# A change to a kernel

A Trainium2 kernel in Tile. Each change is traced through the code before it is run; then its result is given, and at the end why.

## The inputs

From the reference program:

~~~python
kernel_name = 'mk_macaron_d1_jaxref_r8_0ca6c4'
~~~

The reference program's inputs, by name, type and shape:

~~~text
L0_attn_x: float32 [8, 512, 128]
L0_attn_Wq: float32 [128, 128]
L0_attn_bq: float32 [128]
L0_attn_Wk: float32 [128, 128]
L0_attn_bk: float32 [128]
L0_attn_Wv: float32 [128, 128]
L0_attn_bv: float32 [128]
L0_attn_gamma: float32 [128]
L0_attn_beta: float32 [128]
L0_ffn_ln_gamma: float32 [128]
L0_ffn_ln_beta: float32 [128]
L0_ffn_router_w: float32 [8, 128]
L0_ffn_gate_up_w: float32 [8, 768, 128]
L0_ffn_down_w: float32 [8, 128, 384]
L0_ffn_shared_gate_up_w: float32 [256, 128]
L0_ffn_shared_down_w: float32 [128, 128]
~~~

## The kernel

This version passes the check below. Lines that stand in the diff are not repeated here, as marked.

~~~python
from contextlib import ExitStack
import concourse.bass as bass
import concourse.tile as tile
from concourse import mybir
from concourse.masks import make_identity
from concourse._compat import with_exitstack
F32 = mybir.dt.float32
F16 = mybir.dt.float16
U32 = mybir.dt.uint32
I32 = mybir.dt.int32
AF = mybir.ActivationFunctionType
ALU = mybir.AluOpType
AX = mybir.AxisListType
P = 128
H = 128
NB = 8
W = 4
NE = 8
NF = 3
FF = NF * P
EW = 3 * FF
TOPK = 32
EPS = 1e-5
NEG_SLOPE = 0.01
TINY = 2.0**-126
TAKEN = -3.0e38
NG = 2
GB = NB // NG
GW = GB * W
GT = GW * P
# ... lines 31 to 39 stand in the diff
    tc: tile.TileContext,
    x: bass.AP,
    wqkvT: bass.AP,
    bqk: bass.AP,
    bv: bass.AP,
    attn_gamma: bass.AP,
    attn_beta: bass.AP,
    ffn_gb: bass.AP,
    router_wT: bass.AP,
    expert_w: bass.AP,
    sh_gate_upT: bass.AP,
    sh_downT: bass.AP,
    out: bass.AP,
):
    nc = tc.nc
    x_t = x.rearrange("b (w p) h -> b p w h", p=P)
    out_t = out.rearrange("b (w p) h -> b p w h", p=P)
    const = ctx.enter_context(tc.tile_pool(name="const", bufs=1))
    wts = ctx.enter_context(tc.tile_pool(name="wts", bufs=1))
    xpool = ctx.enter_context(tc.tile_pool(name="xpool", bufs=NB))
    grp = ctx.enter_context(tc.tile_pool(name="grp", bufs=2))
    one = ctx.enter_context(tc.tile_pool(name="one", bufs=1))
    front = ctx.enter_context(tc.tile_pool(name="front", bufs=GB))
    attn = ctx.enter_context(tc.tile_pool(name="attn", bufs=GB))
    work = ctx.enter_context(tc.tile_pool(name="work", bufs=2))
    small = ctx.enter_context(tc.tile_pool(name="small", bufs=2 * GB))
    hid = ctx.enter_context(tc.tile_pool(name="hid", bufs=3))
    gat = ctx.enter_context(tc.tile_pool(name="gat", bufs=4))
    ps_gu = ctx.enter_context(tc.tile_pool(name="ps_gu", bufs=3, space=bass.MemoryType.PSUM))
    ps_t = ctx.enter_context(tc.tile_pool(name="ps_t", bufs=1, space=bass.MemoryType.PSUM))
    ps_y = ctx.enter_context(tc.tile_pool(name="ps_y", bufs=1, space=bass.MemoryType.PSUM))
    ps_m = ctx.enter_context(tc.tile_pool(name="ps_m", bufs=3, space=bass.MemoryType.PSUM))
    dram = ctx.enter_context(tc.tile_pool(name="dram", bufs=1, space=bass.MemoryType.DRAM))
    xs = [xpool.tile([P, W, H], F32, tag="x", name=f"x_{b}") for b in range(NB)]
    for b in range(GB):
        nc.sync.dma_start(xs[b], x_t[b])
    gb = const.tile([P, 2], F32, tag="gb", name="gb")
    nc.sync.dma_start(gb, ffn_gb)
    rwT = const.tile([P, NE], F32, tag="rwT", name="rwT")
    nc.sync.dma_start(rwT, router_wT)
    gus = wts.tile([P, 2, P], F32, tag="gus", name="gu_sh")
    nc.sync.dma_start(gus, sh_gate_upT.rearrange("h (c f) -> h c f", f=P))
    dns = wts.tile([P, H], F32, tag="dns", name="dn_sh")
    nc.sync.dma_start(dns, sh_downT)
    for b in range(GB, NB):
        nc.sync.dma_start(xs[b], x_t[b])
    ew = wts.tile([P, NE * EW], F32, tag="ew", name="ew")
    for e in range(NE):
        nc.sync.dma_start(ew[:, e * EW : (e + 1) * EW], expert_w[e])
    wqkv = const.tile([P, 3, H], F32, tag="wqkv", name="wqkv")
    nc.sync.dma_start(wqkv, wqkvT.rearrange("t h o -> h t o"))
    bqk_sb = const.tile([P, 2], F32, tag="bqk", name="bqk_sb")
    nc.sync.dma_start(bqk_sb, bqk)
    bv_sb = const.tile([P, 1, H], F32, tag="bv", name="bv_sb")
    nc.sync.dma_start(bv_sb[:, 0, :], bv.to_broadcast([P, H]))
    ga_sb = const.tile([P, 1, H], F32, tag="ga", name="ga_sb")
    nc.sync.dma_start(ga_sb[:, 0, :], attn_gamma.to_broadcast([P, H]))
    be_sb = const.tile([P, 1, H], F32, tag="be", name="be_sb")
    nc.sync.dma_start(be_sb[:, 0, :], attn_beta.to_broadcast([P, H]))
    ident = const.tile([P, P], F32, tag="ident", name="ident")
    make_identity(nc, ident)
    mhalf = const.tile([P, GW], F32, tag="mhalf", name="mhalf")
    nc.gpsimd.memset(mhalf, -0.5)
    ones = const.tile([P, P], F32, tag="ones", name="ones")
    nc.gpsimd.memset(ones, 1.0)
    before = const.tile([P, P], F32, tag="before", name="before")
    nc.gpsimd.memset(before, 1.0)
    nc.gpsimd.affine_select(
        before, before, [[1, P]], ALU.is_gt, 0.0, base=0, channel_multiplier=-1
    )
    tri = const.tile([P, NE, NE], F32, tag="tri", name="tri")
    nc.gpsimd.memset(tri, 1.0)
    nc.gpsimd.affine_select(
        tri, tri, [[1, NE], [-1, NE]], ALU.is_ge, 0.0, base=0, channel_multiplier=0
    )
    zero = const.tile([1, H], F32, tag="zero", name="zero")
    nc.gpsimd.memset(zero, 0.0)
    def iota(name, shape, pattern, base=0, channel_multiplier=0, dtype=F32):
        t = const.tile(shape, dtype, tag=name, name=name)
        nc.gpsimd.iota(
            t, pattern, base=base, channel_multiplier=channel_multiplier,
            allow_small_or_imprecise_dtypes=True,
        )
        return t
    rev8 = iota("rev8", [P, 1, NE], [[0, 1], [-1, NE]], base=NE)
    lane = iota("lane", [P, 1, P], [[0, 1], [1, P]])
    tno = iota("tno", [P, 1, NTP], [[0, 1], [1, NTP]])
    fills = iota("fills", [P, 1, GW], [[0, 1], [P, GW]])
    toks = const.tile([P, 2, GW, 1], F16, tag="toks", name="toks")
    for k in range(2):
        sign = 1 - 2 * k
        nc.gpsimd.iota(
            toks[:, k], [[sign * P, GW], [0, 1]], base=sign, channel_multiplier=sign,
            allow_small_or_imprecise_dtypes=True,
        )
    spare = iota("spare", [P, NTP], [[P, NTP]], base=1 + 2 * GT, channel_multiplier=1)
    PAD = GW // 2
    csum = []
    for i in range(2):
        t = const.tile([P, PAD + GW, NE], F32, tag=f"cs{i}", name=f"csum_{i}")
        nc.gpsimd.memset(t[:, 0:PAD, :], 0.0)
        csum.append(t)
    def stats(src, name):
        st = small.tile([P, W, 6], F32, tag="st", name=f"st{name}")
        mv = small.tile([P, W, 2], F32, tag="mv", name=f"mv{name}")
        for w in range(W):
            nc.vector.bn_stats(st[:, w, :], src[:, w, :])
        for w in range(W):
            nc.vector.bn_aggr(mv[:, w, :], st[:, w, :])
        return mv
    def scales(mv, name, factor=1.0, eps=EPS):
        ve = small.tile([P, W], F32, tag="ve", name=f"ve{name}")
        nc.gpsimd.tensor_scalar(ve, mv[:, :, 1], factor, eps, ALU.mult, ALU.add)
        rstd = small.tile([P, W], F32, tag="rstd", name=f"rstd{name}")
        nc.gpsimd.tensor_tensor(rstd, ve, mhalf[:, 0:W], ALU.pow)
        return rstd
    def shifts(mv, rstd, name):
        nb = small.tile([P, W], F32, tag="nb", name=f"nb{name}")
        nc.vector.scalar_tensor_tensor(nb, mv[:, :, 0], -1.0, rstd, ALU.mult, ALU.mult)
        return nb
    def normalize(dst, src, mv, rstd):
        for w in range(W):
            nc.vector.tensor_scalar(
                dst[:, w, :], src[:, w, :], mv[:, w, 0:1], rstd[:, w : w + 1],
                ALU.subtract, ALU.mult,
            )
    def normalize_act(dst, src, rstd, nb):
        for w in range(W):
            nc.scalar.activation(
                dst[:, w, :], src[:, w, :], AF.Identity,
                bias=nb[:, w : w + 1], scale=rstd[:, w : w + 1],
            )
    def transposed(src, name, n=W):
        tp = ps_m.tile([P, W, P], F32, tag="m", name=name)
        for w in range(n):
            nc.tensor.transpose(tp[:, w, :], src[:, w, :], ident)
        return tp
    routed = {}
    class Routing:
        pass
    def begin(key, g):
        r = routed[key, g] = Routing()
        r.rows = dram.tile([1 + GT, H], F32, tag=f"n{key}{g}", name=f"rows_{key}_{g}")
# ... lines 183 to 230 stand in the diff
        full = [P, GW, NE]
        def big(tag):
            return one.tile(full, F32, tag=tag, name=f"{tag}_{key}_{g}")
        def col(tag):
            return one.tile([P, GW, 1], F32, tag=tag, name=f"{tag}_{key}_{g}")
        mx, sm, m0, m1, i0 = (col(t) for t in ("mx", "sm", "m0", "m1", "i0"))
        pr, eq, o0, o1 = (big(t) for t in ("pr", "eq", "o0", "o1"))
        nc.vector.tensor_reduce(mx[:, :, 0], lgs, AX.X, ALU.max)
        nc.vector.tensor_tensor(pr, lgs, mx.to_broadcast(full), ALU.subtract)
        nc.scalar.activation(pr, pr, AF.Exp)
        nc.vector.tensor_reduce(sm[:, :, 0], pr, AX.X, ALU.add)
# ... lines 242 to 248 stand in the diff
            nc.vector.tensor_tensor(eq, eq, rev8.to_broadcast(full), ALU.mult)
            nc.vector.tensor_reduce(i0[:, :, 0], eq, AX.X, ALU.max)
            nc.vector.tensor_tensor(
                o, rev8.to_broadcast(full), i0.to_broadcast(full), ALU.is_equal
# ... lines 253 to 261 stand in the diff
        nc.vector.tensor_copy(a[:, PAD:, :], own)
        step = 1
        while step < GW:
            nc.vector.tensor_tensor(
                c[:, PAD:, :], a[:, PAD:, :], a[:, PAD - step : PAD + GW - step, :], ALU.add
            )
            a, c = c, a
            step *= 2
        rank = ps_m.tile([P, W, P], F32, tag="m", name=f"rank_{key}_{g}")
        rank = rank.rearrange("p a b -> p (a b)")[:, 0 : (GW + 1) * NE]
# ... lines 272 to 278 stand in the diff
        nc.vector.tensor_tensor(
            cmp, cnt.to_broadcast([P, NE, GW]), fills.to_broadcast([P, NE, GW]), ALU.is_gt
        )
        tiles = one.tile([P, 1, NE], F32, tag="tiles", name=f"tiles_{key}_{g}")
        nc.vector.tensor_reduce(tiles[:, 0, :], cmp, AX.X, ALU.add)
        upto = one.tile([P, NE, NE], F32, tag="upto", name=f"upto_{key}_{g}")
        nc.vector.tensor_tensor(upto, tri, tiles.to_broadcast([P, NE, NE]), ALU.mult)
        end = one.tile([P, 1, NE], F32, tag="end", name=f"end_{key}_{g}")
        nc.vector.tensor_reduce(end[:, 0, :], upto, AX.X, ALU.add)
# ... lines 288 to 294 stand in the diff
        for k, o in ((0, o0), (1, o1)):
            nc.vector.tensor_tensor(eq, o, at, ALU.mult)
            nc.vector.tensor_reduce(posf[:, k, :], eq, AX.X, ALU.add)
        pos = one.tile([P, 2 * GW, 1], U32, tag="pos", name=f"pos_{key}_{g}")
        nc.vector.tensor_copy(pos[:, :, 0], posf.rearrange("p k w -> p (k w)"))
        lo = one.tile([P, 2 * GW, 1], U32, tag="lo", name=f"lo_{key}_{g}")
# ... lines 301 to 307 stand in the diff
            ALU.is_equal,
        )
# ... lines 310 to 316 stand in the diff
        for q in range(0, 2 * GW, part):
            lanes = work.tile([P, part, P], F16, tag="lanes", name=f"lanes_{key}_{g}_{q}")
            nc.vector.tensor_tensor(
                lanes, lane.to_broadcast([P, part, P]),
                lo[:, q : q + part, :].to_broadcast([P, part, P]), ALU.is_equal,
            )
            for j in range(part):
                i = q + j
# ... lines 325 to 331 stand in the diff
        nc.vector.scalar_tensor_tensor(r.src, signed, -1.0, signed, ALU.mult, ALU.max)
        whose = one.tile([P, NTP, NE], F32, tag="whose", name=f"whose_{key}_{g}")
        nc.vector.tensor_tensor(
            whose, end.to_broadcast([P, NTP, NE]),
            tno.rearrange("p o t -> p t o").to_broadcast([P, NTP, NE]), ALU.is_le,
        )
        ex = one.tile([P, NTP], F32, tag="ex", name=f"ex_{key}_{g}")
        nc.vector.tensor_reduce(ex, whose, AX.X, ALU.add)
        r.off = grp.tile([P, NTP], I32, tag="off", name=f"off_{key}_{g}")
        nc.vector.tensor_scalar(r.off, ex, float(NE - 1), float(EW), ALU.min, ALU.mult)
        second = one.tile([P, NTP], F32, tag="second", name=f"second_{key}_{g}")
        nc.vector.tensor_scalar(second, signed, 0.0, float(GT), ALU.is_lt, ALU.mult)
        r.dst = grp.tile([P, NTP], U32, tag="dst", name=f"dst_{key}_{g}")
        nc.vector.tensor_tensor(second, second, r.src, ALU.add)
        nobody = one.tile([P, NTP], F32, tag="nobody", name=f"nobody_{key}_{g}")
        nc.vector.scalar_tensor_tensor(nobody, signed, 0.0, spare, ALU.is_equal, ALU.mult)
        nc.vector.tensor_tensor(r.dst, second, nobody, ALU.add)
        th = col("th")
        nc.vector.tensor_tensor(th, m0, m1, ALU.subtract)
        nc.scalar.activation(th, th, AF.Tanh, scale=0.5)
# ... lines 352 to 457 stand in the diff
                nc.vector.scalar_tensor_tensor(
# ... lines 459 to 498 stand in the diff
            m8 = small.tile([P, W, 8], F32, tag="am8", name=f"am8_{b}_{r}")
            for w in range(W):
                nc.vector.max(m8[:, w, :], src[:, w, :])
# ... lines 502 to 594 stand in the diff
    from concourse.bass_utils import run_bass_kernel_spmd
    a = {k: np.asarray(v) for k, v in inputs.items()}
    down = a["L0_ffn_down_w"].transpose(0, 2, 1).reshape(NE, NF, P, H).transpose(0, 2, 1, 3)
    arrays = {
        "x": a["L0_attn_x"],
        "wqkvT": np.stack([a["L0_attn_Wq"].T, a["L0_attn_Wk"].T, a["L0_attn_Wv"].T]),
        "bqk": np.stack([a["L0_attn_bq"], a["L0_attn_bk"]], axis=1),
        "bv": a["L0_attn_bv"][None],
        "attn_gamma": a["L0_attn_gamma"][None],
        "attn_beta": a["L0_attn_beta"][None],
        "ffn_gb": np.stack([a["L0_ffn_ln_gamma"], a["L0_ffn_ln_beta"]], axis=1),
        "router_wT": a["L0_ffn_router_w"].T,
        "expert_w": np.concatenate(
            [a["L0_ffn_gate_up_w"].transpose(0, 2, 1), down.reshape(NE, P, NF * H)], axis=2
        ),
        "sh_gate_upT": a["L0_ffn_shared_gate_up_w"].T,
        "sh_downT": a["L0_ffn_shared_down_w"].T,
    }
    arrays = {f"in_{k}": np.ascontiguousarray(v) for k, v in arrays.items()}
    nc = bacc.Bacc("TRN2", target_bir_lowering=False, num_devices=1)
    args = [
        nc.dram_tensor(k, v.shape, mybir.dt.from_np(v.dtype), kind="ExternalInput").ap()
        for k, v in arrays.items()
    ]
    out = nc.dram_tensor("out_x", a["L0_attn_x"].shape, F32, kind="ExternalOutput").ap()
    with tile.TileContext(nc) as tc:
        kernel_body(tc, *args, out)
    r = run_bass_kernel_spmd(nc, [arrays], core_ids=[0])
    return r.results[0]["out_x"]
~~~

## The check

Each version is built for the chip and then run in the instruction-level simulator with its race detector on. The run must end, and the outputs must be finite and agree with the reference within bounds. A version can fail by a data race, a semaphore race, a deadlock, NaN or inf, wrong values, a read of memory that it has not written, or a refusal by the build. The simulator fills memory that was never written with NaN and refuses most reads of bytes that still belong to an earlier tile. Tile gives a tile its slot at its first write; tiles of one tag take their slots in the order in which the code first writes them, while other ready work may be reordered; a deadlock over slots is found when the kernel is built.

## Change 1, to the kernel above

~~~diff
--- before.py
+++ after.py
@@ -31,9 +31,12 @@
 NT = 2 * GT // P + NE - 1
 NTP = (NT + 3) // 4 * 4
 CH = 4
-LAG = 0
-EACH = 3
-LEAD = 0
+LAG = 4
+LEAST = 1.5
+HEAD = 1.0
+AHEAD = 12
+LAST = 5
+BUDGET = (2.5, 4.2, 4.2, 2.5)
 @with_exitstack
 def kernel_body(
     ctx: ExitStack,
@@ -183,48 +186,52 @@
         r.ys = dram.tile([1 + 2 * GT + NTP * P, H], F32, tag=f"y{key}{g}", name=f"ys_{key}_{g}")
         nc.sync.dma_start(r.rows[0:1, :], zero)
         r.lgs = grp.tile([P, GW, NE], F32, tag="lgs", name=f"lgs_{key}_{g}")
-        r.nT = {}
-    def norm(key, b, on_act):
+        r.nT, r.yg = {}, {}
+    def norm(key, b):
         g, i = divmod(b, GB)
         r = routed[key, g]
         xb = xs[b]
         nm = f"_{key}_{b}"
         mv = stats(xb, nm)
-        yield
+        yield 1.3
         rstd = scales(mv, nm, 1.0 + EPS, EPS * EPS)
-        n = front.tile([P, W, H], F32, tag="n1", name=f"n1_{key}_{b}")
-        if on_act:
-            normalize_act(n, xb, rstd, shifts(mv, rstd, nm))
-        else:
-            normalize(n, xb, mv, rstd)
+        yield 0.2
+        nb = shifts(mv, rstd, nm)
+        n = work.tile([P, W, H], F32, tag="n1", name=f"n1_{key}_{b}")
+        normalize_act(n, xb, rstd, nb)
         rows_t = r.rows[1 : 1 + GT, :].rearrange("(b w p) h -> b p w h", p=P, w=W)
         nc.sync.dma_start(rows_t[i], n)
-        yield
+        yield 0.4
         tp = transposed(n, f"nTp_{key}_{b}")
+        yield 0.2
         nT = r.nT[b] = front.tile([P, W, P], F32, tag="nT", name=f"nT_{key}_{b}")
         nc.scalar.activation(nT, tp, AF.Identity, bias=gb[:, 1:2], scale=gb[:, 0:1])
-        yield
+        yield 0.2
         lg = ps_m.tile([P, W, P], F32, tag="m", name=f"lg_{key}_{b}")
         for w in range(W):
             nc.tensor.matmul(lg[:, w, 0:NE], nT[:, w, :], rwT, start=True, stop=True)
+        yield 0.4
         nc.vector.tensor_copy(r.lgs[:, i * W : (i + 1) * W, :], lg[:, :, 0:NE])
-        yield
+        yield 0.3
     def shared(key, b):
         g = b // GB
         xb, nT = xs[b], routed[key, g].nT[b]
-        pg = ps_gu.tile([P, W, P], F32, tag="gu", name=f"pgs_{key}_{b}")
+        pg = ps_m.tile([P, W, P], F32, tag="m", name=f"pgs_{key}_{b}")
         nc.tensor.matmul(pg, gus[:, 0, :], nT, start=True, stop=True)
-        pu = ps_gu.tile([P, W, P], F32, tag="gu", name=f"pus_{key}_{b}")
-        nc.tensor.matmul(pu, gus[:, 1, :], nT, start=True, stop=True)
+        yield 0.6
         s = work.tile([P, W, P], F32, tag="ss", name=f"ss_{key}_{b}")
         nc.scalar.activation(s, pg, AF.Silu)
+        pu = ps_m.tile([P, W, P], F32, tag="m", name=f"pus_{key}_{b}")
+        nc.tensor.matmul(pu, gus[:, 1, :], nT, start=True, stop=True)
+        yield 0.6
         nc.vector.tensor_tensor(s, pu, s, ALU.mult)
-        yield
+        yield 0.7
         ysh = ps_m.tile([P, W, H], F32, tag="m", name=f"ysh_{key}_{b}")
         for w in range(W):
             nc.tensor.matmul(ysh[:, w, :], s[:, w, :], dns, start=True, stop=True)
+        yield 0.6
         nc.vector.tensor_tensor(xb, ysh, xb, ALU.add)
-        yield
+        yield 0.7
     def route(key, g):
         r = routed[key, g]
         lgs = r.lgs
@@ -242,7 +249,7 @@
         nc.vector.reciprocal(sm, sm)
         nc.vector.tensor_tensor(pr, pr, sm.to_broadcast(full), ALU.mult)
         nc.vector.scalar_tensor_tensor(pr, pr, TINY, pr, ALU.is_ge, ALU.mult)
-        yield
+        yield 0.9
         def first(o, m):
             nc.vector.tensor_reduce(m[:, :, 0], pr, AX.X, ALU.max)
             nc.vector.tensor_tensor(eq, pr, m.to_broadcast(full), ALU.is_equal)
@@ -253,9 +260,9 @@
             )
         first(o0, m0)
         nc.vector.scalar_tensor_tensor(pr, o0, -4.0, pr, ALU.mult, ALU.add)
-        yield
+        yield 1.9
         first(o1, m1)
-        yield
+        yield 1.6
         a, c = csum
         own = big("own")
         nc.vector.tensor_tensor(own, o0, o1, ALU.add)
@@ -272,7 +279,7 @@
         rank = rank.rearrange("p (w e) -> p w e", e=NE)
         nc.tensor.matmul(rank, ones, a[:, PAD - 1 :, :], start=True, stop=False)
         nc.tensor.matmul(rank[:, 0:GW, :], before, own, start=False, stop=True)
-        yield
+        yield 3.0
         cmp = one.tile([P, NE, GW], F32, tag="cmp", name=f"cmp_{key}_{g}")
         cnt = one.tile([P, NE, 1], F32, tag="cnt", name=f"cnt_{key}_{g}")
         nc.vector.tensor_copy(cnt[:, :, 0], rank[:, GW, :])
@@ -288,7 +295,7 @@
         base = one.tile([P, 1, NE], F32, tag="base", name=f"base_{key}_{g}")
         nc.vector.tensor_tensor(base, end, tiles, ALU.subtract)
         nc.vector.tensor_scalar(base, base, float(P), None, ALU.mult)
-        yield
+        yield 1.9
         at = big("at")
         nc.vector.tensor_tensor(at, rank[:, 0:GW, :], base.to_broadcast(full), ALU.add)
         posf = one.tile([P, 2, GW], F32, tag="posf", name=f"posf_{key}_{g}")
@@ -301,7 +308,7 @@
         nc.vector.tensor_scalar(lo, pos, P - 1, None, ALU.bitwise_and)
         hi = one.tile([P, 2 * GW, 1], U32, tag="hi", name=f"hi_{key}_{g}")
         nc.vector.tensor_scalar(hi, pos, 7, None, ALU.logical_shift_right)
-        yield
+        yield 2.2
         hot = one.tile([P, 2 * GW, NTP], F16, tag="hot", name=f"hot_{key}_{g}")
         nc.vector.tensor_tensor(
             hot, tno.to_broadcast([P, 2 * GW, NTP]), hi.to_broadcast([P, 2 * GW, NTP]),
@@ -310,7 +317,7 @@
         for k in range(2):
             h = hot[:, k * GW : (k + 1) * GW, :]
             nc.vector.tensor_tensor(h, h, toks[:, k].to_broadcast([P, GW, NTP]), ALU.mult)
-        yield
+        yield 2.8
         inv = ps_m.tile([P, W, P], F32, tag="m", name=f"inv_{key}_{g}")
         inv = inv.rearrange("p a b -> p (a b)")[:, 0:NTP]
         part = 8
@@ -325,7 +332,7 @@
                 nc.tensor.matmul(
                     inv, lanes[:, j, :], hot[:, i, :], start=(i == 0), stop=(i == 2 * GW - 1)
                 )
-            yield
+            yield 1.3
         r.src = grp.tile([P, NTP], U32, tag="src", name=f"src_{key}_{g}")
         signed = one.tile([P, NTP], F32, tag="signed", name=f"signed_{key}_{g}")
         nc.vector.tensor_copy(signed, inv)
@@ -352,106 +359,91 @@
         r.gates = grp.tile([P, 2, GW], F32, tag="gates", name=f"gates_{key}_{g}")
         nc.vector.tensor_scalar(r.gates[:, 0, :], th[:, :, 0], 0.25, 0.25, ALU.mult, ALU.add)
         nc.vector.tensor_scalar(r.gates[:, 1, :], th[:, :, 0], -0.25, 0.25, ALU.mult, ALU.add)
-        yield
-    def experts(key, g):
-        r = routed[key, g]
-        r.written, r.group = [], f"ys_{key}_{g}"
-        got, offs, hs, ys = {}, {}, {}, {}
-        def fetch(c):
+        yield 1.3
+    class Experts:
+        def __init__(self, key, g):
+            self.r, self.nm = routed[key, g], f"{key}_{g}"
+            self.got, self.offs, self.hs, self.ps, self.ys = {}, {}, {}, {}, {}
+            self.group = f"ys_{key}_{g}"
+        def fetch(self, t):
+            c, j = divmod(t, CH)
+            if j == 0:
+                self.got[c] = gat.tile([P, CH, H], F32, tag="xg", name=f"xg_{self.nm}_{c}")
+            nc.gpsimd.indirect_dma_start(
+                self.got[c][:, j, :], None, self.r.rows,
+                bass.IndirectOffsetOnAxis(ap=self.r.src[:, t : t + 1], axis=0),
+            )
+        def turn(self, c):
             n = min(CH, NT - c * CH)
-            xg = gat.tile([P, CH, H], F32, tag="xg", name=f"xg_{key}_{g}_{c}")
-            for j in range(n):
-                t = c * CH + j
-                nc.gpsimd.indirect_dma_start(
-                    xg[:, j, :], None, r.rows,
-                    bass.IndirectOffsetOnAxis(ap=r.src[:, t : t + 1], axis=0),
-                )
-            got[c] = xg, n
-        def turn(c):
-            xg, n = got[c]
-            tp = transposed(xg, f"xTp_{key}_{g}_{c}", n)
-            xT = gat.tile([P, CH, P], F32, tag="xT", name=f"xT_{key}_{g}_{c}")
+            tp = transposed(self.got[c], f"xTp_{self.nm}_{c}", n)
+            xT = gat.tile([P, CH, P], F32, tag="xT", name=f"xT_{self.nm}_{c}")
             nc.scalar.activation(
                 xT[:, 0:n, :], tp[:, 0:n, :], AF.Identity, bias=gb[:, 1:2], scale=gb[:, 0:1]
             )
             _, vals = nc.values_load_multi_w_load_instructions(
-                r.off[0:1, c * CH : c * CH + CH], engines=[mybir.EngineType.PE],
+                self.r.off[0:1, c * CH : c * CH + CH], engines=[mybir.EngineType.PE],
                 min_val=0, max_val=(NE - 1) * EW,
                 skip_runtime_bounds_check_because="clamped to the last expert's offset",
             )
             for j in range(n):
-                offs[c * CH + j] = vals[j]
-            got[c] = xT, n
-        def up(t):
-            xT = got[t // CH][0][:, t % CH, :]
-            o = offs[t]
-            pg = ps_gu.tile([P, FF], F32, tag="gu", name=f"pg_{key}_{g}_{t}")
+                self.offs[c * CH + j] = vals[j]
+            self.got[c] = xT
+        def up(self, t):
+            xT = self.got[t // CH][:, t % CH, :]
+            o = self.offs[t]
+            pg = ps_gu.tile([P, FF], F32, tag="gu", name=f"pg_{self.nm}_{t}")
             nc.tensor.matmul(pg, xT, ew[:, bass.ds(o, FF)], start=True, stop=True)
-            pu = ps_gu.tile([P, FF], F32, tag="gu", name=f"pu_{key}_{g}_{t}")
+            pu = ps_gu.tile([P, FF], F32, tag="gu", name=f"pu_{self.nm}_{t}")
             nc.tensor.matmul(pu, xT, ew[:, bass.ds(o + FF, FF)], start=True, stop=True)
-            s = hid.tile([P, NF, P], F32, tag="s", name=f"s_{key}_{g}_{t}")
-            sf = s.rearrange("p f t -> p (f t)")
-            nc.scalar.activation(sf, pg, AF.Silu)
-            nc.vector.tensor_tensor(sf, pu, sf, ALU.mult)
-            hs[t] = s
-        def flip(t):
-            s = hs[t]
-            tp = ps_t.tile([P, NF, P], F32, tag="t", name=f"hTp_{key}_{g}_{t}")
+            s = hid.tile([P, NF, P], F32, tag="s", name=f"s_{self.nm}_{t}")
+            nc.scalar.activation(s.rearrange("p f t -> p (f t)"), pg, AF.Silu)
+            self.hs[t], self.ps[t] = s, pu
+        def mult(self, t):
+            sf = self.hs[t].rearrange("p f t -> p (f t)")
+            nc.vector.tensor_tensor(sf, self.ps.pop(t), sf, ALU.mult)
+        def flip(self, t):
+            s = self.hs[t]
+            tp = ps_t.tile([P, NF, P], F32, tag="t", name=f"hTp_{self.nm}_{t}")
             for f in range(NF):
                 nc.tensor.transpose(tp[:, f, :], s[:, f, :], ident)
-            hT = hid.tile([P, NF, P], F32, tag="hT", name=f"hT_{key}_{g}_{t}")
+            hT = hid.tile([P, NF, P], F32, tag="hT", name=f"hT_{self.nm}_{t}")
             nc.scalar.copy(hT, tp)
-            hs[t] = hT
-        def down(t):
-            hT, o = hs.pop(t), offs[t]
+            self.hs[t] = hT
+        def down(self, t):
+            hT, o = self.hs.pop(t), self.offs[t]
             c, j = divmod(t, CH)
             if j == 0:
-                ys[c] = ps_y.tile([P, CH, H], F32, tag="y", name=f"y_{key}_{g}_{c}")
-            y = ys[c]
+                self.ys[c] = ps_y.tile([P, CH, H], F32, tag="y", name=f"y_{self.nm}_{c}")
             for f in range(NF):
                 nc.tensor.matmul(
-                    y[:, j, :], hT[:, f, :], ew[:, bass.ds(o + 2 * FF + f * H, H)],
+                    self.ys[c][:, j, :], hT[:, f, :], ew[:, bass.ds(o + 2 * FF + f * H, H)],
                     start=(f == 0), stop=(f == NF - 1),
                 )
-            if j == CH - 1 or t == NT - 1:
-                yb = gat.tile([P, CH, H], F32, tag="yb", name=f"yb_{key}_{g}_{c}")
-                nc.scalar.copy(yb[:, 0 : j + 1, :], y[:, 0 : j + 1, :])
-                for i in range(j + 1):
-                    u = c * CH + i
-                    put = nc.gpsimd.indirect_dma_start(
-                        r.ys, bass.IndirectOffsetOnAxis(ap=r.dst[:, u : u + 1], axis=0),
-                        yb[:, i, :], None,
-                    )
-                    put = put.ins
-                    tc.declare_no_dep(put, group=r.group, reason="rows of other tokens")
-                    tc.add_to_no_dep_group(r.group, put)
-                    r.written.append(put)
-        chunks = (NT + CH - 1) // CH
-        ahead = 3
-        for c in range(min(ahead, chunks)):
-            fetch(c)
-        for t in range(NT + 2):
-            if t < NT:
-                if t % CH == 0:
-                    c = t // CH
-                    turn(c)
-                    if c + ahead < chunks:
-                        fetch(c + ahead)
-                up(t)
-            if 0 <= t - 1 < NT:
-                flip(t - 1)
-            if 0 <= t - 2 < NT:
-                down(t - 2)
-            yield
+        def bring(self, c):
+            n = min(CH, NT - c * CH)
+            yb = gat.tile([P, CH, H], F32, tag="yb", name=f"yb_{self.nm}_{c}")
+            nc.scalar.copy(yb[:, 0:n, :], self.ys[c][:, 0:n, :])
+            self.ys[c] = yb
+        def put(self, t):
+            c, j = divmod(t, CH)
+            put = nc.gpsimd.indirect_dma_start(
+                self.r.ys, bass.IndirectOffsetOnAxis(ap=self.r.dst[:, t : t + 1], axis=0),
+                self.ys[c][:, j, :], None,
+            ).ins
+            tc.declare_no_dep(put, group=self.group, reason="rows of other tokens")
+            tc.add_to_no_dep_group(self.group, put)
+    def load(key, b):
+        g, i = divmod(b, GB)
+        r = routed[key, g]
+        yg = r.yg[b] = gat.tile([P, 2, W, H], F32, tag="yg", name=f"yg_{key}_{b}")
+        ys_t = r.ys[1 : 1 + 2 * GT, :].rearrange("(k b w p) h -> b k p w h", k=2, p=P, w=W)
+        for k in range(2):
+            nc.sync.dma_start(yg[:, k], ys_t[i, k])
     def combine(key, b):
         g, i = divmod(b, GB)
         r = routed[key, g]
         xb = xs[b]
-        yg = gat.tile([P, 2, W, H], F32, tag="yg", name=f"yg_{key}_{b}")
-        ys_t = r.ys[1 : 1 + 2 * GT, :].rearrange("(k b w p) h -> b k p w h", k=2, p=P, w=W)
-        for k in range(2):
-            nc.sync.dma_start(yg[:, k], ys_t[i, k])
-        yield
+        yg = r.yg[b]
         for w in range(W):
             for k in range(2):
                 q = i * W + w
@@ -459,40 +451,44 @@
                     xb[:, w, :], yg[:, k, w, :], r.gates[:, k, q : q + 1], xb[:, w, :],
                     ALU.mult, ALU.add,
                 )
-        yield
+            if w % 2:
+                yield 1.4
     def attention(b):
         xb = xs[b]
         h = attn.tile([P, W, H], F32, tag="h", name=f"ha_{b}")
         mv = stats(xb, f"_a_{b}")
-        yield
+        yield 1.3
         rstd = scales(mv, f"_a_{b}")
+        yield 0.2
         normalize_act(h, xb, rstd, shifts(mv, rstd, f"_a_{b}"))
         nc.gpsimd.tensor_tensor(xb, xb, be_sb.to_broadcast([P, W, H]), ALU.add)
-        yield
+        yield 0.5
         tp = transposed(h, f"hTp_{b}")
+        yield 0.3
         hT = attn.tile([P, W, P], F32, tag="a0", name=f"haT_{b}")
         nc.scalar.copy(hT, tp)
-        yield
-        qkT = []
+        yield 0.3
+        qkT, pqk = [], []
         for i, s in enumerate("qk"):
             pq = ps_m.tile([P, W, P], F32, tag="m", name=f"p{s}_{b}")
             nc.tensor.matmul(pq, wqkv[:, i, :], hT, start=True, stop=True)
+            yield 0.4
             t = attn.tile([P, W, P], F32, tag=f"a{i + 1}", name=f"{s}T_{b}")
             nc.scalar.activation(t, pq, AF.Identity, bias=bqk_sb[:, i : i + 1])
             qkT.append(t)
-        yield
+        pv = ps_m.tile([P, W, H], F32, tag="m", name=f"pv_{b}")
+        for w in range(W):
+            nc.tensor.matmul(pv[:, w, :], hT[:, w, :], wqkv[:, 2, :], start=True, stop=True)
+        yield 0.4
+        v = attn.tile([P, W, H], F32, tag="v", name=f"v_{b}")
+        nc.vector.tensor_tensor(v, pv, bv_sb.to_broadcast([P, W, H]), ALU.add)
         psc = ps_m.tile([P, W, P], F32, tag="m", name=f"psc_{b}")
         for w in range(W):
             nc.tensor.matmul(psc[:, w, :], qkT[0][:, w, :], qkT[1][:, w, :], start=True, stop=True)
+        yield 0.7
         sc = attn.tile([P, W, P], F32, tag="sc", name=f"sc_{b}")
         nc.scalar.activation(sc, psc, AF.Copy, scale=float(H) ** -0.5)
-        yield
-        pv = ps_m.tile([P, W, H], F32, tag="m", name=f"pv_{b}")
-        for w in range(W):
-            nc.tensor.matmul(pv[:, w, :], hT[:, w, :], wqkv[:, 2, :], start=True, stop=True)
-        v = attn.tile([P, W, H], F32, tag="v", name=f"v_{b}")
-        nc.vector.tensor_tensor(v, pv, bv_sb.to_broadcast([P, W, H]), ALU.add)
-        yield
+        yield 0.3
         tk = attn.tile([P, W, P], F32, tag="a0", name=f"tk_{b}")
         src = sc
         for r in range(TOPK // 8):
@@ -502,93 +498,205 @@
             if r == 0:
                 nm = small.tile([P, W], F32, tag="nm", name=f"nm_{b}")
                 nc.vector.tensor_scalar(nm, m8[:, :, 0], -1.0, None, ALU.mult)
-            yield
+            yield 0.9
             for w in range(W):
                 nc.vector.match_replace(tk[:, w, :], m8[:, w, :], src[:, w, :], TAKEN)
+            src = tk
+            yield 1.1
             if r == 0:
                 for w in range(W):
                     nc.scalar.activation(
                         sc[:, w, :], sc[:, w, :], AF.Exp, bias=nm[:, w : w + 1]
                     )
-            src = tk
-            yield
         nc.vector.scalar_tensor_tensor(sc, tk, TAKEN, sc, ALU.is_equal, ALU.mult)
+        yield 0.7
+        tp = transposed(sc, f"pTp_{b}")
         rs = small.tile([P, W, 1], F32, tag="rs", name=f"rs_{b}")
         nc.vector.tensor_reduce(rs[:, :, 0], sc, AX.X, ALU.add)
         nc.vector.reciprocal(rs, rs)
-        yield
-        tp = transposed(sc, f"pTp_{b}")
+        yield 0.9
         pT = attn.tile([P, W, P], F32, tag="a1", name=f"pT_{b}")
         nc.scalar.copy(pT, tp)
-        yield
+        yield 0.3
         po = ps_m.tile([P, W, H], F32, tag="m", name=f"po_{b}")
         for w in range(W):
             nc.tensor.matmul(po[:, w, :], pT[:, w, :], v[:, w, :], start=True, stop=True)
+        yield 0.4
         o = attn.tile([P, W, H], F32, tag="a2", name=f"o_{b}")
         for w in range(W):
-            nc.scalar.activation(
-                o[:, w, :], po[:, w, :], AF.Copy, scale=rs[:, w, :]
-            )
+            nc.scalar.activation(o[:, w, :], po[:, w, :], AF.Copy, scale=rs[:, w, :])
+        yield 0.4
         nc.vector.scalar_tensor_tensor(o, o, NEG_SLOPE, o, ALU.mult, ALU.max)
+        yield 0.7
         nc.gpsimd.tensor_tensor(o, o, h, ALU.add)
-        yield
+        yield 0.3
         mv = stats(o, f"_o_{b}")
-        yield
+        yield 1.3
         rstd = scales(mv, f"_o_{b}")
+        yield 0.2
         normalize_act(o, o, rstd, shifts(mv, rstd, f"_o_{b}"))
+        yield 0.4
         nc.gpsimd.tensor_tensor(o, o, ga_sb.to_broadcast([P, W, H]), ALU.mult)
+        yield 0.3
         nc.vector.tensor_tensor(xb, xb, o, ALU.add)
-        yield
+        yield 0.7
     def chain(*gens):
         for g in gens:
             yield from g
-    def together(gens, lag=0):
-        gens, n = list(gens), 0
-        live = dict(enumerate(gens))
+    def together(gens, lag=0, least=0.0):
+        live, n = dict(enumerate(gens)), 0
         while live:
+            spent = 0.0
             for i in list(live):
                 if n >= i * lag:
                     try:
-                        next(live[i])
+                        cost = next(live[i])
                     except StopIteration:
                         del live[i]
                         continue
-                    yield
+                    spent += cost
+                    yield cost
             n += 1
-    def side(main, beside, each, lead=0):
-        for _ in range(lead):
-            next(beside, None)
-        for _ in main:
-            for _ in range(each):
-                next(beside, None)
-        for _ in beside:
-            pass
+            if live and spent < least:
+                yield least - spent
+    class Beside:
+        def __init__(self):
+            self.gens, self.credit = [], 0.0
+        def add(self, gen):
+            self.gens.append(gen)
+        def step(self):
+            while self.gens:
+                try:
+                    return next(self.gens[0])
+                except StopIteration:
+                    self.gens.pop(0)
+            return None
+        def spend(self, us):
+            self.credit += us
+            while self.credit > 0:
+                cost = self.step()
+                if cost is None:
+                    self.credit = 0.0
+                    return
+                self.credit -= cost
+        def drain(self, until=lambda: False):
+            while not until() and self.step() is not None:
+                pass
+            self.credit = 0.0
     def blocks(g):
         return range(g * GB, (g + 1) * GB)
-    def run(gen):
-        for _ in gen:
-            pass
-    def per_block(b):
-        return chain(combine(0, b), attention(b), norm(1, b, True), shared(1, b))
-    def between(g):
+    beside = Beside()
+    def attend(g):
+        for b in blocks(g):
+            load(0, b)
         begin(1, g)
-        return chain(together((per_block(b) for b in blocks(g)), LAG), route(1, g))
+        yield 2.0
+        yield from together(
+            (chain(combine(0, b), attention(b), norm(1, b)) for b in blocks(g)), LAG, LEAST
+        )
+        yield from route(1, g)
     def finish(g):
+        for b in blocks(g):
+            load(1, b)
+        yield 2.0
         for b in blocks(g):
             yield from combine(1, b)
             nc.sync.dma_start(out_t[b], xs[b])
-    for g in range(NG):
-        begin(0, g)
-    run(together(norm(0, b, False) for b in blocks(0)))
-    run(route(0, 0))
-    nc.gpsimd.tensor_scalar(dns, dns, 0.5, None, ALU.mult)
-    run(together(shared(0, b) for b in blocks(0)))
-    run(together((chain(norm(0, b, False), shared(0, b)) for b in blocks(1)), 1))
-    side(experts(0, 0), route(0, 1), 1)
-    side(experts(0, 1), between(0), EACH, LEAD)
-    side(experts(1, 0), between(1), EACH, LEAD)
-    side(experts(1, 1), finish(0), 1)
-    run(finish(1))
+    def ready(gen, stage):
+        yield from gen
+        fetchable.add(stage)
+    tc_guard = tc.manual_schedule()
+    with tc_guard:
+        for g in range(NG):
+            begin(0, g)
+        first = Beside()
+        first.add(together(norm(0, b) for b in blocks(0)))
+        first.drain()
+        fetchable = set()
+        nc.gpsimd.tensor_scalar(dns, dns, 0.5, None, ALU.mult)
+        other = Beside()
+        other.add(together((chain(norm(0, b)) for b in blocks(1)), 1))
+        other.add(together((shared(0, b) for b in blocks(0)), 1))
+        other.add(together((shared(0, b) for b in blocks(1)), 1))
+        for _ in ready(route(0, 0), 0):
+            other.spend(HEAD)
+        stages = [(0, 0), (0, 1), (1, 0), (1, 1)]
+        ex = []
+        tiles = [(s, t) for s in range(len(stages)) for t in range(NT)]
+        asked = 0
+        def ask(n, upto):
+            nonlocal asked
+            while n and asked < min(upto, len(tiles)) and tiles[asked][0] in fetchable:
+                s, t = tiles[asked]
+                if s == len(ex):
+                    ex.append(Experts(*stages[s]))
+                ex[s].fetch(t)
+                asked += 1
+                n -= 1
+        def chunk_of(i):
+            s, t = tiles[i]
+            return s, t // CH
+        turned = set()
+        def turn(i):
+            if i < len(tiles) and chunk_of(i) not in turned:
+                s, c = chunk_of(i)
+                last = s * NT + min(NT, (c + 1) * CH)
+                if last <= asked:
+                    turned.add((s, c))
+                    ex[s].turn(c)
+        puts, brings = [], []
+        def put(n):
+            while n and puts:
+                s, t = puts.pop(0)
+                ex[s].put(t)
+                n -= 1
+        ask(AHEAD, AHEAD)
+        beside.gens = other.gens
+        beside.add(ready(route(0, 1), 1))
+        for i in range(len(tiles) + 2):
+            s, t = tiles[min(i, len(tiles) - 1)]
+            if i < len(tiles):
+                if t == NT - LAST and s + 1 < len(stages):
+                    beside.drain(lambda: s + 1 in fetchable)
+                ask(2, i + AHEAD)
+                turn(i)
+                ex[s].up(t)
+            budget = BUDGET[s]
+            for j in brings:
+                ex[j[0]].bring(j[1])
+            brings = []
+            beside.spend(budget / 2)
+            if i < len(tiles):
+                ex[s].mult(t)
+                turn(i + 2)
+            if 1 <= i <= len(tiles):
+                u, v = tiles[i - 1]
+                ex[u].flip(v)
+            put(1 if len(puts) <= CH else 2)
+            beside.spend(budget / 2)
+            if 2 <= i:
+                u, v = tiles[i - 2]
+                ex[u].down(v)
+                if v % CH == CH - 1 or v == NT - 1:
+                    c = v // CH
+                    if v == NT - 1:
+                        put(-1)
+                        ex[u].bring(c)
+                        for k in range(c * CH, NT):
+                            ex[u].put(k)
+                        if u == 0 or u == 1:
+                            beside.add(ready(attend(u), u + 2))
+                            if u == 1:
+                                beside.add(together((shared(1, b) for b in blocks(0)), 1))
+                        if u == 2:
+                            beside.add(together((shared(1, b) for b in blocks(1)), 1))
+                            beside.add(finish(0))
+                    else:
+                        brings.append((u, c))
+                        puts += [(u, k) for k in range(c * CH, (c + 1) * CH)]
+        beside.drain()
+        for _ in finish(1):
+            pass
 def kernel(**inputs):
     import numpy as np
     import concourse.bacc as bacc
~~~

### Trace

1. The diff, in order.
 - Constants: `LAG = 4`, `LEAST`, `HEAD`, `AHEAD`, `LAST`, `BUDGET` replace the old three.
 - `begin`: adds `r.yg`.
 - `norm`: `n1` moves from `front` to `work` (bufs=2). `tp` and `lg` (ps_m, tag `m`) are held over a yield. `nT` stays in `front`.
 - `shared`: `pg` and `pu` move from ps_gu to ps_m tag `m`, with yields between the steps.
 - `route`: the yields carry costs only.
 - `experts` becomes a class with `fetch/turn/up/mult/flip/down/bring/put`. `load` is split from `combine`.
 - `attention`: more yields, and `pv` moves before `psc`.
 - Driver: `Beside`, `tc.manual_schedule()`, and a new order of norm, shared, route and the expert tiles.

2. Sizes. GB = 4, GW = 16, GT = 2048, NT = 2*2048/128 + 7 = 39, NTP = 40. Chunks per stage: 10, the last with 3 tiles. The pool lines lie outside every hunk, so `front` has bufs=GB = 4, `work` 2, `ps_m` 3 and `ps_gu` 3. PSUM banks: 3+1+1+3 = 8, unchanged.

3. `first`: `together(norm(0, b) for b in blocks(0))` with lag 0. Round 3 writes n1 for b0..b3 into 2 slots of `work`; their transposes follow in round 4. Does this lock? On ScalarE, n1 of b2 waits for PE's transposes of b0 and for its rows DMA. PE's b0 transposes need only n1 of b0 and a free `m` slot. So queue by queue it moves on.

4. Round 4 writes four `m` tiles into 3 slots. PE's `tp` of b3 waits for `nT = ... activation(nT, tp...)` of b0 on ScalarE. Before that activation ScalarE has only the n1 work, which needs the transposes of b0 and b1. No cycle arises if each engine keeps its own queue. A single strict order over all engines would block here. The printed lines do not show which of the two `manual_schedule` means, so nothing rests on this step.

5. `nT` in `first`: four tiles nT_0_0..nT_0_3 are written, filling the four `front` slots. Readers of nT_0_0: the `lg` matmuls in `norm`, then `nc.tensor.matmul(pg, gus[:, 0, :], nT...)` and the `pu` matmul in `shared(0, 0)`. The slot is free only after all of these.

6. Who comes next in the code? The gens of `other`, in order:
 - `other.add(together((chain(norm(0, b)) for b in blocks(1)), 1))`
 - `other.add(together((shared(0, b) for b in blocks(0)), 1))`
 - `shared` for blocks(1).

 `step` runs `self.gens[0]` to its end before popping it. So all of norm for b4..b7 is emitted before any `shared(0, 0..3)`. In the old code, `shared(0, b) for b in blocks(0)` ran before the norm of blocks(1).

7. By hand, `for _ in ready(route(0, 0), 0): other.spend(HEAD)`. The first spend gives 1.0 and takes b4's stats (1.3). Later spends reach b4 step 3 (n1), step 4 (`tp_4`) and step 5: `nT = r.nT[b] = front.tile(... tag="nT")`, written by ScalarE. This is the fifth `nT` tile on four slots. nT_0_0..nT_0_3 all still have the readers `shared(0, 0..3)` ahead of them, so no slot is free. One norm costs 3.0, four cost 12.0, and the route has 12 yields (seven, four lane parts, one last), so step 5 of b4 surely falls inside this loop.

8. Can PE reach the freeing reads first? PE's order after `tp_4` holds b4's step 6, `nc.tensor.matmul(lg[:, w, 0:NE], nT[:, w, :], rwT...)`, which reads nT_0_4. The `pg` matmul of `shared(0, 0)` follows. With PE in code order, `lg_0_4` waits for nT_0_4, nT_0_4 waits for the release of an earlier nT, and that release waits for `pgs_0_*` behind `lg_0_4`. This is a cycle.

9. Could a scheduler that reorders ready work lift the `pg` matmul ahead? `pg` is now `ps_m.tile(... tag="m")`, and `lg_0_4` carries tag `m` too. Tiles of one tag are first written in code order, so `pgs_0_0` cannot take its first write before `lg_0_4`. Under the old ps_gu tag this bar was absent. The cycle therefore holds whichever way `manual_schedule` orders other work. Another escape would be a different tile for blocks(1), but tag `"nT"` is the same for all b and key.

10. The same shape recurs later: `beside.add(ready(attend(u), u + 2))` for u == 1 is queued before `shared(1, b) for b in blocks(0)`. Then `norm(1, 4)` needs an `nT` slot while nT_1_0..3 await their shared reads.

11. `attend` in `m`: an `m` tile is held after chain steps 6, 8, 9, 10, 11, 22, 24, 36 and 38. With lag 4 at most two blocks hold one (s = 10: steps 10 and 6; s = 22: steps 22 and 10), and main's `turn` adds one: 3 slots suffice. `a0`, `a1` and `a2` hold one live tile per block in 4 slots.

12. `shared` with lag 1: `ss` is written in step 2 and last read in step 4. b0's step 4 precedes b2's step 2 in the same round, so 2 slots do. In `Experts`, `mult` pops `ps[t]` before the next `up`: two of three gu slots are live.

13. `put` uses `declare_no_dep` within the group, as before. `dst` rows are distinct: token rows, or `spare` rows from 1 + 2*GT up. `load` reads `r.ys` in `attend`, added after the stage's last puts are emitted. No new unordered access shows.

14. Weighing: step 3-4 depends on an unseen meaning of `manual_schedule`, but its only bad outcome is also a lock. Steps 7-9 are certain: eight `nT` tiles must live on four slots, and the reads that would free them are queued behind matmuls that need the fifth. The build's slot assignment is expected to find no way forward, before any value is computed. Forecast: deadlock.

Verdict before the run: it deadlocks (chance of passing: 6 in 100).

### Result

The version deadlocked.

~~~text
DeadlockException: Deadlock detected!
Tile nT_0_4_470 (needed by I-471, InstActivation from kernel.py::208) is waiting for a slot of tag 'nT' of pool 'front' (bufs=4); all of that tag's slots are held by nT_0_0_297, nT_0_1_299, nT_0_2_301, nT_0_3_303.
If the tiles on a line above must be live at the same time, raise bufs= for their tag or give some of them another tag.
  line 728, in kernel: with tile.TileContext(nc) as tc:
~~~

## Trying a fix

Steps 7 to 9 found this: the fifth tile, `nT_0_4`, needs a slot while `nT_0_0` to `nT_0_3` hold all four, their `shared(0, b)` reads queued later. Eight live `nT` tiles need eight slots, which also covers step 10's repeat and keeps the new order.

~~~diff
--- before.py
+++ after.py
@@ -63,5 +63,5 @@
     grp = ctx.enter_context(tc.tile_pool(name="grp", bufs=2))
     one = ctx.enter_context(tc.tile_pool(name="one", bufs=1))
-    front = ctx.enter_context(tc.tile_pool(name="front", bufs=GB))
+    front = ctx.enter_context(tc.tile_pool(name="front", bufs=NB))
     attn = ctx.enter_context(tc.tile_pool(name="attn", bufs=GB))
     work = ctx.enter_context(tc.tile_pool(name="work", bufs=2))
~~~

Both groups' `nT` tiles now fit, and each `nT_1_b` follows the reads of `shared(0, b)`. Since `n1` left `front`, eight 2 KiB slots cost the former 16 KiB; the printed tiles total about 201 of 208 KiB. The main risk is tag `m`: `shared` at lag 1 can hold all three slots when `turn` asks for one, but its next step releases one. Step 4's four tiles remain a smaller risk. Chance of passing: 77 in 100.

The patched version passed the check.

The run confirms that eight slots of `nT` remove the lock and that the later `attend` order also builds; it was not run on a chip. It does not show that step 10's order would lock with four slots. The patch cures the fault and keeps the change's order. It gives up 8 KiB per partition in `front` against the failing version. Queuing `shared(0, b)` before `norm(0, b + GB)` is another place to mend. With four slots `shared(1, b)` would have to come before `norm(1, b + GB)` as well, because of the order that step 10 describes.

## Why change 1 failed

The rule that decides this is that, when all of a tag's slots are held, a tile waits for one until the last use of one of the tiles that hold them is done; when the last uses of all those tiles wait behind the tile itself, nothing can move. It comes from `bufs=GB` in the code and from the first-write order of tiles of one tag.

Before the change, `shared(0, b) for b in blocks(0)` stood ahead of the norms of blocks(1), and `per_block` put `shared(1, b)` right after `norm(1, b)`. Four slots were enough for that order.

On a chip. The build stops while the instructions are being ordered, so no program exists and nothing reaches a chip.

The trace in hindsight. The forecast was right. Step 7 decided it, with steps 8 and 9 closing the cycle. The recounts hold: 3.0 per norm, 12 yields in `route`, 39 tiles and ten chunks per stage. The build stopped before the memory accesses of step 13 could be tested; the patched version ran them and passed.

Steps 3 and 4 left the meaning of `manual_schedule` open. The patched version keeps four `m` tiles on three slots in `first` and passes, so that order does not lock. Step 10 named a second lock at `norm(1, 4)`. No run reached it with four slots, and with eight it does not arise.

To carry over. When work is reordered through a queue that exhausts one generator before the next, count the live tiles of each tag from first write to last reader in emitted order. If the tag has fewer slots, check that the reads freeing a slot do not themselves wait for the tile that needs it, through data, an engine's queue or the slots of another tag. Emitting those reads first is one way to ensure this, but it is not required: in `first`, four `n1` tiles pass on two slots of `work` although their transposes are emitted later.
